# A change to a kernel

A Trainium2 kernel in raw Bass. Each change is traced through the code before it is run; then its result is given, and at the end why.

## The inputs

From the reference program:

~~~python
kernel_name = 'mk_adj_resnorm_d2_adj_r2_ad8b26'
_drawn_inputs = setup_inputs
def setup_inputs(seed: int=0):
    np.random.seed(seed)
    _w = jnp.asarray
    def _rec_inputs():
        import jax
        import jax.numpy as jnp
        _gk = jax.random.key(seed)
        x = -9.806e-05 + 1 * jax.random.normal(jax.random.fold_in(_gk, 1), (4096, 64), jnp.float32)
        _a = jax.random.bernoulli(jax.random.fold_in(_gk, 2), 0.000976562, (4096, 4096))
        _a = jnp.logical_or(_a, jnp.swapaxes(_a, -1, -2))
        _a = jnp.logical_or(_a, jnp.eye(4096, dtype=bool))
        adj = _a.astype(jnp.int32)
        return (x, adj)
    x, adj = _rec_inputs()
    def _L0_gnn_setup():
        import jax, jax.numpy as jnp
        import numpy as np
        ALPHA = 0.2
        NEG_BIG = -9000000000000000.0
        key = jax.random.key(seed)
        k1, k2, k3, k4, k5 = jax.random.split(key, 5)
        N, M, F_in, F_out = (4096, 4096, 64, 64)
        item_embs = jax.random.normal(k1, (N, F_in), dtype=jnp.float32)
        entity_embs = jax.random.normal(k2, (M, F_in), dtype=jnp.float32)
        adj = jax.random.randint(k3, (N, M), 0, 2, dtype=jnp.int32)
        W = jax.random.normal(k4, (F_in, F_out), dtype=jnp.float32)
        a = jax.random.normal(k5, (2 * F_out, 1), dtype=jnp.float32)
        return {'item_embs': item_embs, 'entity_embs': entity_embs, 'adj': adj, 'W': W, 'a': a}
    _L0_gnn_all = _L0_gnn_setup()
    _L0_gnn_in = {k: v for k, v in _L0_gnn_all.items() if k in ('entity_embs', 'W', 'a')}
    del _L0_gnn_all
    def _L1_gnn_setup():
        import jax, jax.numpy as jnp
        import numpy as np
        N = 6144
        IN_C = 64
        OUT_C = 64
        NEG_INF = -1000000000.0
        key = jax.random.key(seed)
        k1, k2, k3, k4 = jax.random.split(key, 4)
        x = jax.random.normal(k1, (N, IN_C), dtype=jnp.float32)
        edge_index = jax.random.randint(k2, (N, N), 0, 2, dtype=jnp.int32)
        weight_w = jax.random.normal(k3, (IN_C, OUT_C), dtype=jnp.float32) * (1.0 / np.sqrt(IN_C))
        weight_a = jax.random.normal(k4, (2 * OUT_C, 1), dtype=jnp.float32) * (1.0 / np.sqrt(OUT_C))
        bias = jnp.zeros((OUT_C,), dtype=jnp.float32)
        return {'x': x, 'edge_index': edge_index, 'weight_w': weight_w, 'weight_a': weight_a, 'bias': bias}
    _L1_gnn_all = _L1_gnn_setup()
    _L1_gnn_in = {k: v for k, v in _L1_gnn_all.items() if k in ('weight_w', 'weight_a', 'bias')}
    del _L1_gnn_all
    return {'x': x, 'adj': adj, 'L0_gnn_entity_embs': _L0_gnn_in['entity_embs'], 'L0_gnn_W': _L0_gnn_in['W'], 'L0_gnn_a': _L0_gnn_in['a'], 'L1_gnn_weight_w': _L1_gnn_in['weight_w'], 'L1_gnn_weight_a': _L1_gnn_in['weight_a'], 'L1_gnn_bias': _L1_gnn_in['bias']}
def setup_inputs(seed=0):
    import zlib
    import numpy as np
    out = dict(_drawn_inputs(seed))
    spreads = {'L1_gnn_bias': (0.0, 0.1)}
    factors = {}
    for name, (base, spread) in spreads.items():
        noise = np.random.default_rng([zlib.crc32(name.encode()), seed]).standard_normal(out[name].shape)
        drawn = base * np.exp(spread * noise) if base else spread * noise
        out[name] = jnp.asarray(drawn.astype(out[name].dtype))
    for name, factor in factors.items():
        out[name] = (out[name] * factor).astype(out[name].dtype)
    return out
~~~

## The kernel

This version passes the check below. Parts that the changes do not touch are left out, as marked.

~~~python
from contextlib import ExitStack
import concourse.bass as bass
from concourse import mybir
F32 = mybir.dt.float32
BF16 = mybir.dt.bfloat16
FP8 = mybir.dt.float8e4
I8 = mybir.dt.int8
I32 = mybir.dt.int32
ALU = mybir.AluOpType
ACT = mybir.ActivationFunctionType
AX = mybir.AxisListType
P = 128
ALPHAS = (0.2, 0.01)
LN_EPS = 1e-5
ONE_AS_INT8, HALF_AS_INT8 = 56.0, 48.0
MASK_MARGIN = 60.0
WIDTHS = ((4, 8, 8, 8, 4), (4, 8, 8, 8, 4))
SEEDS = ((22, 28, 28, 22, 4), (28, 18, 18, 10, 0))
def build(nc, x, adj, E, W0, a0, W1, a1, bias, out):
    N, F = x.shape
    F1 = F + 1
    G = 32
    JT = N // P
    chunks = [(l, sum(w[:c]), w[c]) for l, w in enumerate(WIDTHS) for c in range(len(w))]
    NCH = len(chunks)
    NC = len(WIDTHS[0])
    assert all(sum(w) == JT for w in WIDTHS)
    RT = max(max(w) for w in WIDTHS)
    CW = RT * P
    HALF = N // 2
    Q = 4
    QW = N // Q
    BY_ACT = WIDTHS[0][0] + WIDTHS[0][1]
    AHEAD = 2 * (WIDTHS[0][0] + 1)
    EARLY_J = 10
    SEED_AHEAD = 2
    LAG = 2
    SETUP_AT = 3
    GT = 4
    PB = 3
    ZB = 3
    BANK = 512
    FIRSTS = (0, NC)
    LASTS = (NC - 1, NCH - 1)
    u_scr = nc.dram_tensor("u_row_scratch", [N], BF16, kind="Internal").ap()
    s_scr = nc.dram_tensor("S_rows_scratch", [2, N], F32, kind="Internal").ap()
    with ExitStack() as ctx:
        def sb(name, shape, dt=F32):
            return ctx.enter_context(nc.sbuf_tensor(name, shape, dt))
        def sem(name):
            return ctx.enter_context(nc.semaphore(name))
        v = sb("v", [P, JT, N], FP8)
        v_bytes = v[:, :, :].bitcast(I8)
        adj_in = sb("adj_in", [P, 2, HALF], I32)
        u_row = sb("u_row", [P, N], BF16)
        S_row = sb("S_row", [P, 2, CW])
        Pm = sb("Pm", [P, PB, CW])
        VE = sb("VE", [P, JT, F])
        X = sb("X", [P, JT, F1])
        junk = sb("junk", [P, 2, 5 * N // 16], I8)
        D = sb("D", [P, 2, RT, P], BF16)
# ... lines 62 to 89 left out
        flag = sb("flag", [P, 2, RT])
# ... lines 91 to 94 left out
        ext = sb("ext", [P, 3])
        g3 = sb("g3", [P, 3])
        uoff = sb("uoff", [P, 2])
        tmin, halfR, Alo1, Alo2, Alo, K = (sb(n, [P, 1]) for n in ("tmin", "halfR", "Alo1", "Alo2", "Alo", "K"))
        tanh_bias = sb("tanh_bias", [P, 1])
        acol = sb("acol", [F, 4])
        prod = Pm[:, 0:2, :].rearrange("p a b -> p (a b)").rearrange("p (n f) -> p n f", f=F)
# ... lines 102 to 108 left out
        zps = ctx.enter_context(nc.psum_tensor("zps", [P, ZB, CW], F32))
        acc = ctx.enter_context(nc.psum_tensor("acc", [P, 2, BANK], F32))
        w_loaded, b_loaded, e_loaded, x_loaded = sem("w_loaded"), sem("b_loaded"), sem("e_loaded"), sem("x_loaded")
        adj_landed = [sem("adj_landed0"), sem("adj_landed1")]
        S_landed = [sem("S_landed0"), sem("S_landed1")]
        u_landed = [sem(f"u_landed{c}") for c in range(NC)]
        scr_written, out_written = sem("scr_written"), sem("out_written")
# ... lines 116 to 124 left out
        uS_ready, uS_turned, rows_saved = sem("uS_ready"), sem("uS_turned"), sem("rows_saved")
        colsum_done, tot_done, totrep_saved = sem("colsum_done"), sem("tot_done"), sem("totrep_saved")
        totW_done, totW_saved = sem("totW_done"), sem("totW_saved")
        tanh_done, compared, max_done, D_ready = sem("tanh_done"), sem("compared"), sem("max_done"), sem("D_ready")
        turned, z_done, exp_done, pv_done = sem("turned"), sem("z_done"), sem("exp_done"), sem("pv_done")
        seed_done = sem("seed_done")
        acc_saved, proj_done, o_saved = sem("acc_saved"), sem("proj_done"), sem("o_saved")
# ... lines 132 to 137 left out
        def layer(C):
            return chunks[C][0]
        def R(C):
            return chunks[C][2]
        def xcols(C):
            return slice(chunks[C][1], chunks[C][1] + chunks[C][2])
        def rows(C):
            return slice(chunks[C][1] * P, (chunks[C][1] + chunks[C][2]) * P)
        def written(event):
            return 32 * min(event, NC - 1) + 16 * (event == NC)
        def early(q):
            n = chunks[NC - 1][1]
            if q == Q - 1:
                return slice(n * P, N)
            return slice(q * n // (Q - 1) * P, (q + 1) * n // (Q - 1) * P)
        def u_of(q):
            return [c for c in range(NC) if early(q).start < rows(c).stop and rows(c).start < early(q).stop]
        users = []
        for C in range(NCH):
            for J in range(JT):
                if C in FIRSTS:
                    users += [("totals", layer(C))] * (J == 2) + [("totals W", layer(C))] * (J == 5)
                else:
                    users += [("sums", C - 1)] * (J == 4) + [("rows", C - 1)] * (J == 22 and layer(C) == 0)
                users += [("step", JT * C + J)]
            if C in LASTS:
                users += [("sums", C)]
# ... lines 165 to 167 left out
        def buf(what, number):
            return place[what, number] % ZB
        def wait_buf(eng, what, number):
            n = place[what, number]
            if n >= ZB:
                what, number = users[n - ZB]
                eng.wait_ge({"step": exp_done, "sums": o_saved, "rows": rows_saved, "totals": totrep_saved,
                             "totals W": totW_saved, "u": u_saved}[what],
                            {"rows": number + 2, "u": JT // GT + 1}.get(what, number + 1))
        seeded_steps = set()
        for C in range(NCH):
# ... lines 179 to 185 left out
        def seeded(k):
            return k in seeded_steps
        def seeds(k):
            return sum(seeded(i) for i in range(k))
        def wait_v(eng, H):
            if H < 2 * BY_ACT:
                eng.wait_ge(tanh_done, H + 1)
            else:
                eng.wait_ge(compared, H + 1 - 2 * BY_ACT)
        def wait_S(eng, C):
            if C < 2:
                eng.wait_ge(S_first_landed[C], 16)
            else:
                eng.wait_ge(S_landed[C % 2], 16 * (C // 2))
        def group_tiles(C):
            return 2 if R(C) > 4 else 1
        def pieces_before(C):
            return Q * sum(R(c) for c in range(C))
        def u_bank(g):
            z = g // 2 % 2 if g < JT // GT else buf("u", NC - 1)
            return zps[:, z, g % 2 * BANK:(g % 2 + 1) * BANK]
        def udiag(g):
            return D[:, g // 2 % 2, g % 2 * GT:(g % 2 + 1) * GT, :]
        def stored(C):
            return 16 * (C - NC + 1)
        def halves_at(C, J):
            if C + 1 >= NC:
                return []
            first, end = max(AHEAD, 2 * chunks[C + 1][1]), 2 * (chunks[C + 1][1] + R(C + 1))
            return [h for h in range(first, end) if (h - first) * 27 // (end - first) == J]
        def pieces_at(C, J):
            if C + 1 == NC:
                n = (Q - 2) * R(NC)
                return [(i, i % R(NC), i // R(NC)) for i in range(n) if EARLY_J + i * (JT - EARLY_J) // n == J]
            if C + 1 == NCH:
                return []
            n = Q * R(C + 1)
            return [(i, i // Q, i % Q) for i in range(n) if i * 29 // n + 1 == J]
        def chain(eng, sem_, count):
            def link(ins):
                count[0] += 1
                ins.then_inc(sem_, 1)
                eng.wait_ge(sem_, count[0])
            return link
        @block.sync
        def _(sp):
            def load_half(H):
                if H >= 2:
                    wait_v(sp, H - 2)
                sp.dma_start(adj_in[:, H % 2, :], adj[H // 2 * P:(H // 2 + 1) * P, H % 2 * HALF:(H % 2 + 1) * HALF])\
                    .then_inc(adj_landed[H % 2], 16)
            def load_S(C):
                if C >= 2:
                    sp.wait_ge(z_done, JT * (C - 1) - seeds(JT * (C - 1)))
                    sp.wait_ge(seed_done, seeds(JT * (C - 1)))
                sp.dma_start(S_row[:, C % 2, 0:R(C) * P], s_scr[layer(C):layer(C) + 1, rows(C)]
                             .broadcast_to([P, R(C) * P])).then_inc(S_landed[C % 2], 16)
            def store_rows(C):
                sp.wait_ge(rows_saved, C + 2)
                if C < NC - 1:
                    sp.dma_start(u_scr[rows(C)].rearrange("(n m) -> n m", m=P), rowsU[0:R(C), :])\
                        .then_inc(scr_written, 16)
                sp.dma_start(s_scr[1, rows(C)].rearrange("(n m) -> n m", m=P), rowsS[0:R(C), :])\
                    .then_inc(scr_written, 16)
# ... lines 250 to 252 left out
            def store_out(C):
                sp.wait_ge(new_done, C + 1)
                sp.dma_start(out[rows(C), :].rearrange("(r p) f -> p r f", p=P), tB[:, 0:R(C), :])\
                    .then_inc(out_written, 16)
            sp.dma_start(wraw[:, 0, :], W0).then_inc(w_loaded, 16)
            for k in range(2):
                sp.dma_start(acol[:, k:k + 1], a0[k * F:(k + 1) * F, :]).then_inc(w_loaded, 16)
            sp.dma_start(VE[:, :, :], E.rearrange("(n p) f -> p n f", p=P)).then_inc(e_loaded, 16)
            for H in range(AHEAD):
                load_half(H)
            for C in range(NCH):
                for J in range(JT):
                    for H in halves_at(C, J):
                        load_half(H)
                if C == NC - 1:
                    sp.wait_ge(max_done, pieces_before(NC))
                    sp.wait_ge(scr_written, written(NC - 2))
                    for c in range(NC - 2):
                        load_u(c)
# ... lines 272 to 275 left out
                    store_rows(NC - 1)
                    sp.wait_ge(scr_written, written(NC))
                    load_S(NC + 1)
                elif 1 <= C < NC:
                    store_rows(C - 1)
                    load_S(C + 1)
                elif NC < C < NCH - 1:
                    load_S(C + 1)
                if C > NC:
                    store_out(C - 1)
            store_out(NCH - 1)
            sp.wait_ge(out_written, stored(NCH - 1))
        def epilogue(eng, ns, link, C, sums=None, squares=None, inverse=None, scores=None):
            n = R(C)
            b3 = [P, n, F]
            xs = X[:, xcols(C), 0:F]
            h, tAf, tBf = o[:, 0:n, 0:F], tA[:, 0:n, 0:F], tB[:, 0:n, :]
            def per_row(t):
                return t.unsqueeze(2).broadcast_to(b3)
            def per_feature(t):
                return t.unsqueeze(1).broadcast_to(b3)
            eng.wait_ge(totW_saved, layer(C) + 1)
            eng.wait_ge(proj_done, C + 1)
            eng.wait_ge(D_ready, C + 1)
            link(ns.tensor_tensor(tA[:, 0:n, :], flag[:, C % 2, 0:n].unsqueeze(2).broadcast_to([P, n, F1]),
                                  totW[:, :].unsqueeze(1).broadcast_to([P, n, F1]), ALU.mult))
            eng.wait_ge(o_saved, C + 1)
            ns.tensor_tensor(o[:, 0:n, :], o[:, 0:n, :], tA[:, 0:n, :], ALU.add).then_inc(flag_added, 1)
            if C in LASTS:
                reciprocal(C)
            eng.wait_ge(rden_done, C + 1)
            link(ns.tensor_tensor(h, h, per_row(rden[:, 0:n]), ALU.mult))
            if C == 0:
                eng.wait_ge(x_loaded, 16)
            link(ns.tensor_tensor(tBf, h, xs, ALU.add))
            if layer(C) == 0:
                ns.tensor_scalar(tAf, tBf, 0.0, -3.0e38, ALU.min, ALU.max).then_inc(min_done, 1)
                eng.wait_ge(min_done, C + 1)
                link(ns.tensor_tensor(tBf, tBf, tAf, ALU.subtract))
                link(ns.tensor_tensor(tBf, tBf, xs, ALU.add))
                eng.wait_ge(elu_done, C + 1)
                link(ns.tensor_scalar(h, h, 1.0, -1.0, ALU.mult, ALU.add))
                ns.tensor_tensor(tBf, tBf, h, ALU.add).then_inc(y_done, 1)
            else:
                if C == NC:
                    eng.wait_ge(b_loaded, 16)
                ns.tensor_tensor(tBf, tBf, per_feature(bias_bc[:, :]), ALU.add).then_inc(y_done, 1)
            if C in LASTS:
                sums(C)
            eng.wait_ge(tot1_done, C + 1)
            link(ns.tensor_scalar(mean[:, 0:n], tot1[:, 0:n], -1.0 / F, 0.0, ALU.mult, ALU.add))
            link(ns.tensor_tensor(tBf, tBf, per_row(mean[:, 0:n]), ALU.add))
            ns.tensor_tensor(tAf, tBf, tBf, ALU.mult).then_inc(sq_done, 1)
            (squares if C in LASTS else inverse)(C)
            eng.wait_ge(rstd_done, C + 1)
            ns.tensor_tensor(xs if layer(C) == 0 else tBf, tBf, per_row(rstd[:, 0:n]), ALU.mult).then_inc(new_done, 1)
            if layer(C) == 0:
                eng.wait_ge(new_done, C + 1)
                ns.tensor_tensor(tAf, xs, per_feature(wbc[:, 2, :]), ALU.mult).then_inc(sprod_done, 1)
                ns.tensor_tensor(tBf, xs, per_feature(wbc[:, 3, :]), ALU.mult).then_inc(tprod_done, 1)
                if C in LASTS:
                    scores(C)
        def reciprocal(C):
            nc.vector.wait_ge(flag_added, C + 1)
            nc.vector.reciprocal(rden[:, 0:R(C)], o[:, 0:R(C), F]).then_inc(rden_done, 1)
        @block.gpsimd
        def _(pool):
            link = chain(pool, pool_chain, [0])
            g = nc.gpsimd
            g.memset(identf[:, :], 0.0).then_inc(ident_done, 1)
            g.memset(W1p[:, :], 0.0).then_inc(memsets, 1)
            g.memset(totW[:, F:F1], float(N)).then_inc(memsets, 1)
            g.memset(ones[:, :], 1.0).then_inc(memsets, 1)
            g.memset(onesb[:, :], 1.0).then_inc(memsets, 1)
            for tiles, byte, value in ((slice(0, BY_ACT), ONE_AS_INT8, 1.0), (slice(BY_ACT, JT), HALF_AS_INT8, 0.5)):
                g.memset(u_unit[:, tiles], 1.0 / byte).then_inc(memsets, 1)
                g.memset(g_unit[:, tiles], 1.0 / value).then_inc(memsets, 1)
            g.memset(mhalf[:, :], -0.5).then_inc(memsets, 1)
            g.memset(X[:, :, F:F1], 1.0).then_inc(memsets, 1)
            pool.wait_ge(ident_done, 1)
            g.affine_select(out=identf[:, :], in_=identf[:, :], compare_op=ALU.not_equal, fill=1.0,
                            base=0, pattern=[[-1, P]], channel_multiplier=1).then_inc(ident_done, 1)
            def inverse(C):
                pool.wait_ge(tot2_done, C + 1)
                link(g.tensor_scalar(var[:, 0:R(C)], tot2[:, 0:R(C)], 1.0 / F, LN_EPS, ALU.mult, ALU.add))
                g.tensor_tensor(rstd[:, 0:R(C)], var[:, 0:R(C)], mhalf[:, 0:R(C)], ALU.pow).then_inc(rstd_done, 1)
            def extremes(l):
                pool.wait_ge(ext_done, l + 1)
                g.partition_all_reduce(g3[:, :], ext[:, :], P, bass.bass_isa.ReduceOp.max).then_inc(g3_done, 1)
            pool.wait_ge(wbc_saved, 1)
            pool.wait_ge(x_loaded, 16)
            g.tensor_tensor(xprod, X[:, :, 0:F], wbc[:, 0, :].unsqueeze(1).broadcast_to([P, JT, F]), ALU.mult)\
                .then_inc(xprod_done, 1)
            extremes(0)
            pool.wait_ge(rows_saved, 1)
            pool.dma_start(s_scr[0, :].rearrange("(n m) -> n m", m=P), rowsS[:, :]).then_inc(S_first_written, 16)
            pool.wait_ge(S_first_written, 16)
            for C in range(2):
                pool.dma_start(S_row[:, C, 0:R(C) * P], s_scr[0:1, rows(C)].broadcast_to([P, R(C) * P]))\
                    .then_inc(S_first_landed[C], 16)
            pool.wait_ge(memsets, 5)
            pool.wait_ge(W1p_loaded, 48)
            for half in range(2):
                at, cols = slice(half * F, half * F + F - 1), slice(half * F1, half * F1 + F)
                link(g.tensor_tensor(W1p[at, cols], W1p[at, cols], W1_first[at, :], ALU.subtract))
            for half in range(2):
                g.tensor_copy(W1p[:, half * F1 + F:(half + 1) * F1], identf[:, (half + 1) * F - 1:(half + 1) * F])\
                    .then_inc(W1p_done, 1)
            for C in range(NCH):
                if C in LASTS:
                    inverse(C)
                else:
                    epilogue(pool, g, link, C, inverse=inverse)
                if C == NC - 1:
                    extremes(1)
        @block.scalar
        def _(act):
# ... lines 393 to 403 left out
            act.dma_start(bias_bc[:, :], bias.rearrange("(one f) -> one f", one=1).broadcast_to([P, F]))\
                .then_inc(b_loaded, 16)
            def convert(H):
                act.wait_ge(adj_landed[H % 2], 16 * (H // 2 + 1))
                a.activation(v[:, H // 2, H % 2 * HALF:(H % 2 + 1) * HALF], adj_in[:, H % 2, :], ACT.Tanh,
                             bias=tanh_bias[:, :], scale=40.0, saturate=False).then_inc(tanh_done, 1)
            def save_rows(C):
                act.wait_ge(uS_turned, C + 2)
                if C:
                    act.wait_ge(scr_written, written(C))
                else:
                    act.wait_ge(S_first_written, 16)
                if C < NC - 1:
                    a.activation(rowsU[0:R(C), :], zps[0:R(C), buf("rows", C), 0:P], ACT.Copy)
                a.activation(rowsS[0:R(C), :], zps[0:R(C), buf("rows", C), BANK:BANK + P], ACT.Copy)\
                    .then_inc(rows_saved, 1)
            def save_u(g, sl):
                act.wait_ge(uspread_done, g + 1)
                a.activation(u_row[:, sl], u_bank(g)[:, 0:sl.stop - sl.start], ACT.Copy).then_inc(u_saved, 1)
            def save_totals(l):
                act.wait_ge(tot_done, l + 1)
                a.activation(totrep, zps[0:F, buf("totals", l), 0:1].broadcast_to([F, P]), ACT.Copy)\
                    .then_inc(totrep_saved, 1)
            def save_totals_W(l):
                act.wait_ge(totW_done, l + 1)
                if l:
                    act.wait_ge(flag_added, NC)
                a.activation(totW[:, 0:F], zps[:, buf("totals W", l), 0:F], ACT.Copy)\
                    .then_inc(totW_saved, 1)
            def save_acc(C):
                act.wait_ge(pv_done, JT * (C + 1))
                if 1 <= C <= NC:
                    act.wait_ge(uS_ready, C + 1)
                if C > NC:
                    act.wait_ge(out_written, stored(C - 1))
                w, n = R(C) // 2 * P, group_tiles(C)
                sums = a.activation(acc_sums[:, 0:w], acc[:, 0, 0:w], ACT.Copy)
                if layer(C):
                    sums.then_inc(acc_saved, 1)
                    return
                groups = R(C) // n * G
                a.activation(acc_dens[0:groups, 0:n * P], acc[0:groups, 1, 0:n * P], ACT.Copy)\
                    .then_inc(acc_saved, 1)
            def save_o(C):
                act.wait_ge(proj_done, C + 1)
                if C:
                    act.wait_ge(new_done, C)
                h, n = R(C) // 2, group_tiles(C)
                groups = R(C) // n
                z = zps[:, buf("sums", C), :]
                if layer(C):
                    for s in range(2):
                        last = a.activation(o[:, s * h:(s + 1) * h, :], z[:, 0:h * 2 * P]
                                            .rearrange("p (r c) -> p r c", c=2 * P)[:, :, s * F1:(s + 1) * F1], ACT.Copy)
                    last.then_inc(o_saved, 1)
                    return
                for s in range(2):
                    a.activation(o[:, s * h:(s + 1) * h, 0:F], z[:, 0:h * P]
                                 .rearrange("p (r s f) -> p s r f", s=2, f=F)[:, s], ACT.Copy)
                a.activation(o[:, 0:R(C), F].rearrange("p (q r) -> p r q", r=n),
                             z[:, BANK:BANK + 4 * n].rearrange("p (r q) -> p r q", q=4)[:, :, 0:groups],
                             ACT.Copy).then_inc(o_saved, 1)
            def elu_exp(C):
                act.wait_ge(min_done, C + 1)
                a.activation(o[:, 0:R(C), 0:F], tA[:, 0:R(C), 0:F], ACT.Exp).then_inc(elu_done, 1)
            act.wait_ge(bias_set, 1)
            for H in range(SETUP_AT):
                convert(H)
            for g in range(JT // GT):
                save_u(g, slice(g * GT * P, (g + 1) * GT * P))
            for H in range(SETUP_AT, AHEAD):
                convert(H)
            for C in range(NCH):
                act.wait_ge(ebias_done, 3 * (layer(C) + 1))
                wait_S(act, C)
                for J in range(JT):
                    k = JT * C + J
                    if C not in FIRSTS:
                        if J == 2:
                            save_acc(C - 1)
                        if J == 5:
                            save_o(C - 1)
                        if J == 10 and layer(C) == 0:
                            elu_exp(C - 1)
                        if J == 23 and layer(C) == 0:
                            save_rows(C - 1)
                    elif J == 3:
                        save_totals(layer(C))
                    elif J == 6:
                        save_totals_W(layer(C))
                    for H in halves_at(C, J):
                        if H < 2 * BY_ACT:
                            convert(H)
                    for n in seeds_at.get(k, []):
                        wait_buf(act, "step", n)
                        a.activation(zps[:, buf("step", n), 0:R(C) * P], S_row[:, C % 2, 0:R(C) * P], ACT.Relu,
# ... lines 500 to 518 left out
        def _(dve):
# ... lines 520 to 542 left out
            def scalars(l):
# ... lines 544 to 553 left out
                link(d.tensor_scalar(tmin[:, :], g3[:, 1:2], -1.0, None, ALU.mult))
                if l == 0:
                    link(d.tensor_scalar(uoff[:, 0:1], g3[:, 1:2], 1.0, None, ALU.add))
                link(d.tensor_tensor(halfR[:, :], g3[:, 0:1], g3[:, 1:2], ALU.add))
                link(d.tensor_scalar(halfR[:, :], halfR[:, :], 0.5, MASK_MARGIN, ALU.mult, ALU.add))
                link(d.tensor_scalar(Alo1[:, :], g3[:, 2:3], -(1.0 - al), None, ALU.mult))
                link(d.scalar_tensor_tensor(Alo2[:, :], g3[:, 0:1], -al, Alo1[:, :], ALU.mult, ALU.add))
                link(d.scalar_tensor_tensor(Alo[:, :], g3[:, 0:1], -1.0, Alo2[:, :], ALU.mult, ALU.min))
                link(d.tensor_tensor(K[:, :], Alo[:, :], halfR[:, :], ALU.subtract))
                if l:
                    dve.wait_ge(exp_done, JT * NC)
                d.tensor_scalar(ntau_col[:, :], t_col[:, :], al - 1.0, None, ALU.mult).then_inc(ebias_done, 1)
                d.tensor_scalar(ebias[:, 0, :], t_col[:, :], al, K[:, 0:1], ALU.mult, ALU.add).then_inc(ebias_done, 1)
                d.tensor_scalar(ebias[:, 1, :], t_col[:, :], K[:, 0:1], None, ALU.add).then_inc(ebias_done, 1)
            def column_totals(l):
                V = (VE, X)[l]
                d.tensor_reduce(colsum, V[:, :, 0:F].rearrange("p n f -> p f n"), AX.X, ALU.add).then_inc(colsum_done, 1)
            def compare(H):
                dve.wait_ge(adj_landed[H % 2], 16 * (H // 2 + 1))
                d.tensor_scalar(v[:, H // 2, H % 2 * HALF:(H % 2 + 1) * HALF], adj_in[:, H % 2, :], 0.0, 0.5,
                                ALU.is_gt, ALU.subtract, saturate=False).then_inc(compared, 1)
            def row_max(C, n, r, q):
                at = pieces_before(C) + n
                rt = chunks[C][1] + r
                cols = slice(q * QW, (q + 1) * QW)
                if layer(C) == 0:
                    wait_v(dve, 2 * rt + q // 2)
                if C == 0:
                    dve.wait_ge(u_saved, (q + 1) * QW // (GT * P))
                if C == NC:
                    cols = early(q)
                    for c in u_of(q):
                        if c < NC - 1:
                            dve.wait_ge(u_landed[c], 16)
                        else:
                            dve.wait_ge(u_saved, JT // GT + 1)
                if at >= 2:
                    dve.wait_ge(max_done, at - 1)
                d.tensor_tensor_reduce(out=junk[:, at % 2, 0:cols.stop - cols.start],
                                       in0=v_bytes[:, rt, cols], in1=u_row[:, cols], scale=1.0, scalar=-3.0e38,
                                       op0=ALU.mult, op1=ALU.max, accum_out=um[:, r, q:q + 1]).then_inc(max_done, 1)
            def diagonals(C):
# ... lines 596 to 606 left out
                if C >= 2:
                    dve.wait_ge(flag_added, C - 1)
                    dve.wait_ge(turned, JT * (C - 1))
                link(d.tensor_scalar(flag[:, C % 2, 0:n], um8_, 0.0, 1.0, ALU.is_lt, ALU.mult))
                for r in range(n):
                    last = d.tensor_scalar(D[:, C % 2, r, :], identb[:, :], g8[:, r:r + 1], None, ALU.mult)
                last.then_inc(D_ready, 1)
            def spread_u(g, u, n):
                if g >= GT:
# ... lines 616 to 618 left out
            def sums(C):
                dve.wait_ge(y_done, C + 1)
                d.tensor_reduce(tot1[:, 0:R(C)], tB[:, 0:R(C), :], AX.X, ALU.add).then_inc(tot1_done, 1)
            def squares(C):
                dve.wait_ge(sq_done, C + 1)
                d.tensor_reduce(tot2[:, 0:R(C)], tA[:, 0:R(C), 0:F], AX.X, ALU.add).then_inc(tot2_done, 1)
            def scores(C):
                xc = xcols(C)
                dve.wait_ge(sprod_done, C + 1)
                link(d.tensor_reduce(s_col[:, xc], tA[:, 0:R(C), 0:F], AX.X, ALU.add))
                dve.wait_ge(tprod_done, C + 1)
                link(d.tensor_reduce(t_col[:, xc], tB[:, 0:R(C), :], AX.X, ALU.add))
                dve.wait_ge(uS_turned, C + 1)
                d.tensor_scalar(uS[:, 0, 0:R(C)], t_col[:, xc], uoff[:, 1:2], None, ALU.add)
                d.tensor_scalar(uS[:, 1, 0:R(C)], s_col[:, xc], -(1.0 - ALPHAS[1]), None, ALU.mult)\
                    .then_inc(uS_ready, 1)
# ... lines 635 to 647 left out
            for C in range(NCH):
                wait_S(dve, C)
                nxt = C + 1
                for J in range(JT):
                    k = JT * C + J
                    if C not in FIRSTS:
                        if J == 7:
                            reciprocal(C - 1)
                        if J == 13:
                            sums(C - 1)
                        if J == 17:
                            squares(C - 1)
                        if J == 21 and layer(C) == 0:
                            scores(C - 1)
                    if not seeded(k):
                        dve.wait_ge(turned, k + 1)
                        z = zps[:, buf("step", k), 0:R(C) * P]
                        d.scalar_tensor_tensor(z, S_row[:, C % 2, 0:R(C) * P], tau_col[:, J:J + 1], z,
                                               ALU.max, ALU.add).then_inc(z_done, 1)
                    if J == 1 and C in FIRSTS:
                        column_totals(layer(C))
                    for H in halves_at(C, J):
                        if H >= 2 * BY_ACT:
                            compare(H)
                    for n, r, q in pieces_at(C, J):
                        row_max(nxt, n, r, q)
                    if J == JT - 2 and nxt < NCH and nxt != NC:
# ... lines 675 to 688 left out
        def _(pe):
# ... lines 690 to 701 left out
            def turn_rows(C):
                pe.wait_ge(uS_ready, C + 2)
                wait_buf(pe, "rows", C)
                z, n = buf("rows", C), R(C)
                if C < NC - 1:
                    t.transpose(zps[0:n, z, 0:P], uS[:, 0, 0:n], identf[:, :])
                t.transpose(zps[0:n, z, BANK:BANK + P], uS[:, 1, 0:n], identf[:, :]).then_inc(uS_turned, 1)
# ... lines 709 to 716 left out
            def totals(l):
                pe.wait_ge(colsum_done, l + 1)
                wait_buf(pe, "totals", l)
                t.matmul(zps[0:F, buf("totals", l), 0:1], colsum, ones[:, 0:1], start=True, stop=True)\
                    .then_inc(tot_done, 1)
# ... lines 722 to 726 left out
            def project(C):
                pe.wait_ge(acc_saved, C + 1)
                wait_buf(pe, "sums", C)
                z = buf("sums", C)
                if layer(C):
                    pe.wait_ge(W1p_done, 2)
                    for r in range(R(C) // 2):
                        last = t.matmul(zps[:, z, r * 2 * P:r * 2 * P + 2 * F1], acc_sums[:, r * P:(r + 1) * P],
                                        W1p[:, :], start=True, stop=True)
                    last.then_inc(proj_done, 1)
                    return
                for r in range(R(C) // 2):
                    t.matmul(zps[:, z, r * P:(r + 1) * P], acc_sums[:, r * P:(r + 1) * P],
                             identf[:, :], start=True, stop=True)
                n, groups = group_tiles(C), R(C) // group_tiles(C)
                for r in range(n):
                    last = t.matmul(zps[:, z, BANK + r * 4:BANK + r * 4 + groups],
                                    acc_dens[0:groups * G, r * P:(r + 1) * P], pick[0:groups * G, 0:groups],
                                    start=True, stop=True)
                last.then_inc(proj_done, 1)
            def product(k):
                C, J = k // JT, k % JT
# ... lines 749 to 754 left out
                V, w = (VE[:, J, :], X[:, J, 1:F1])[layer(C)], R(C) // 2 * P
                first, end = J == 0, J == JT - 1
                for s in range(2):
                    last = t.matmul(acc[s * F:(s + 1) * F, 0, 0:w], V, Pm[:, k % PB, s * w:(s + 1) * w],
                                    start=first, stop=end)
                if layer(C):
                    last.then_inc(pv_done, 1)
                    return
                w = group_tiles(C) * P
# ... lines 764 to 777 left out
            for C in range(NCH):
                pe.wait_ge(D_ready, C + 1)
                for J in range(JT):
                    k = JT * C + J
                    if C not in FIRSTS:
                        if J == 4:
                            project(C - 1)
                        if J == 22 and layer(C) == 0:
                            turn_rows(C - 1)
                    elif J == 2:
                        totals(layer(C))
# ... lines 789 to 809 left out
_INS = ["x", "adj", "L0_gnn_entity_embs", "L0_gnn_W", "L0_gnn_a", "L1_gnn_weight_w", "L1_gnn_weight_a", "L1_gnn_bias"]
def kernel(**inputs):
    import numpy as _np
    import concourse.bacc as _bacc
    from concourse.bass_utils import run_bass_kernel_spmd as _run
    nc = _bacc.Bacc("TRN2", target_bir_lowering=False, num_devices=1)
    arrays, args = {}, []
    for name in _INS:
        a = _np.ascontiguousarray(inputs[name])
        arrays[f"in_{name}"] = a
        args.append(nc.dram_tensor(f"in_{name}", a.shape, mybir.dt.from_np(a.dtype), kind="ExternalInput").ap())
    out = nc.dram_tensor("out", inputs["x"].shape, F32, kind="ExternalOutput").ap()
# ... lines 822 to 825 left out
~~~

## The check

Each version is built for the chip and then run in the instruction-level simulator with its race detector on. The run must end, and the outputs must be finite and agree with the reference within bounds. A version can fail by a data race, a semaphore race, a deadlock, NaN or inf, wrong values, a read of memory that it has not written, or a refusal by the build. The simulator fills memory that was never written with NaN and refuses most reads of bytes that still belong to an earlier tile. The race detector takes semaphore waits and drains, with what follows from them, as order. Queue order serves between TensorE's matmuls and transposes, except in the row-tile case below; on another engine it does not order a compute instruction's write after an earlier compute instruction's read, whatever the distance. It also counts as data races, when nothing orders them, two engines on one PSUM bank and 32-partition quadrant, reads included; two matmuls from different row tiles of one tiling mode into one bank and quadrant; and two Pool instructions in which different Q7 cores both read or both write the same 16 partitions, the cores being counted from each operand's start partition. A wait on an engine's compute instruction covers its earlier compute instructions. Most reads of SBUF or PSUM bytes last written under another tensor's name are refused, padding included.

## Change 1, to the kernel above

~~~diff
--- before.py
+++ after.py
@@ -1,4 +1,5 @@
 from contextlib import ExitStack
+from itertools import islice
 import concourse.bass as bass
 from concourse import mybir
 F32 = mybir.dt.float32
@@ -12,10 +13,11 @@
 P = 128
 ALPHAS = (0.2, 0.01)
 LN_EPS = 1e-5
-ONE_AS_INT8, HALF_AS_INT8 = 56.0, 48.0
-MASK_MARGIN = 60.0
+ONE_AS_INT8 = 56.0
+FP8_OF_BYTE_1 = 2.0 ** -9
+MASK_MARGIN = 120.0
 WIDTHS = ((4, 8, 8, 8, 4), (4, 8, 8, 8, 4))
-SEEDS = ((22, 28, 28, 22, 4), (28, 18, 18, 10, 0))
+SEEDS = ((29, 20, 20, 12, 4), (28, 20, 21, 10, 0))
 def build(nc, x, adj, E, W0, a0, W1, a1, bias, out):
     N, F = x.shape
     F1 = F + 1
@@ -30,15 +32,17 @@
     HALF = N // 2
     Q = 4
     QW = N // Q
-    BY_ACT = WIDTHS[0][0] + WIDTHS[0][1]
-    AHEAD = 2 * (WIDTHS[0][0] + 1)
+    BY_ACT = WIDTHS[0][0]
+    PRE = (0, 10, 10, 4)
     EARLY_J = 10
+    SOON, LATE = (7, 10, 13, 17, 21, 22, 23), (12, 14, 18, 23, 27, 28, 29)
     SEED_AHEAD = 2
     LAG = 2
     SETUP_AT = 3
     GT = 4
     PB = 3
     ZB = 3
+    AB = 3
     BANK = 512
     FIRSTS = (0, NC)
     LASTS = (NC - 1, NCH - 1)
@@ -51,7 +55,7 @@
             return ctx.enter_context(nc.semaphore(name))
         v = sb("v", [P, JT, N], FP8)
         v_bytes = v[:, :, :].bitcast(I8)
-        adj_in = sb("adj_in", [P, 2, HALF], I32)
+        adj_in = sb("adj_in", [P, AB, HALF], I32)
         u_row = sb("u_row", [P, N], BF16)
         S_row = sb("S_row", [P, 2, CW])
         Pm = sb("Pm", [P, PB, CW])
@@ -95,7 +99,7 @@
         ext = sb("ext", [P, 3])
         g3 = sb("g3", [P, 3])
         uoff = sb("uoff", [P, 2])
-        tmin, halfR, Alo1, Alo2, Alo, K = (sb(n, [P, 1]) for n in ("tmin", "halfR", "Alo1", "Alo2", "Alo", "K"))
+        tmin, fullR, Alo1, Alo2, Alo, K = (sb(n, [P, 1]) for n in ("tmin", "fullR", "Alo1", "Alo2", "Alo", "K"))
         tanh_bias = sb("tanh_bias", [P, 1])
         acol = sb("acol", [F, 4])
         prod = Pm[:, 0:2, :].rearrange("p a b -> p (a b)").rearrange("p (n f) -> p n f", f=F)
@@ -109,7 +113,7 @@
         zps = ctx.enter_context(nc.psum_tensor("zps", [P, ZB, CW], F32))
         acc = ctx.enter_context(nc.psum_tensor("acc", [P, 2, BANK], F32))
         w_loaded, b_loaded, e_loaded, x_loaded = sem("w_loaded"), sem("b_loaded"), sem("e_loaded"), sem("x_loaded")
-        adj_landed = [sem("adj_landed0"), sem("adj_landed1")]
+        adj_landed = [sem(f"adj_landed{b}") for b in range(AB)]
         S_landed = [sem("S_landed0"), sem("S_landed1")]
         u_landed = [sem(f"u_landed{c}") for c in range(NC)]
         scr_written, out_written = sem("scr_written"), sem("out_written")
@@ -125,7 +129,7 @@
         uS_ready, uS_turned, rows_saved = sem("uS_ready"), sem("uS_turned"), sem("rows_saved")
         colsum_done, tot_done, totrep_saved = sem("colsum_done"), sem("tot_done"), sem("totrep_saved")
         totW_done, totW_saved = sem("totW_done"), sem("totW_saved")
-        tanh_done, compared, max_done, D_ready = sem("tanh_done"), sem("compared"), sem("max_done"), sem("D_ready")
+        tanh_done, clamped, max_done, D_ready = sem("tanh_done"), sem("clamped"), sem("max_done"), sem("D_ready")
         turned, z_done, exp_done, pv_done = sem("turned"), sem("z_done"), sem("exp_done"), sem("pv_done")
         seed_done = sem("seed_done")
         acc_saved, proj_done, o_saved = sem("acc_saved"), sem("proj_done"), sem("o_saved")
@@ -152,13 +156,15 @@
             return slice(q * n // (Q - 1) * P, (q + 1) * n // (Q - 1) * P)
         def u_of(q):
             return [c for c in range(NC) if early(q).start < rows(c).stop and rows(c).start < early(q).stop]
+        def epilogue_at(C):
+            return LATE if 1 <= C < NC - 1 else SOON
         users = []
         for C in range(NCH):
             for J in range(JT):
                 if C in FIRSTS:
                     users += [("totals", layer(C))] * (J == 2) + [("totals W", layer(C))] * (J == 5)
                 else:
-                    users += [("sums", C - 1)] * (J == 4) + [("rows", C - 1)] * (J == 22 and layer(C) == 0)
+                    users += [("sums", C - 1)] * (J == 4) + [("rows", C - 1)] * (J == epilogue_at(C)[5] and layer(C) == 0)
                 users += [("step", JT * C + J)]
             if C in LASTS:
                 users += [("sums", C)]
@@ -191,7 +197,7 @@
             if H < 2 * BY_ACT:
                 eng.wait_ge(tanh_done, H + 1)
             else:
-                eng.wait_ge(compared, H + 1 - 2 * BY_ACT)
+                eng.wait_ge(clamped, H + 1 - 2 * BY_ACT)
         def wait_S(eng, C):
             if C < 2:
                 eng.wait_ge(S_first_landed[C], 16)
@@ -208,11 +214,8 @@
             return D[:, g // 2 % 2, g % 2 * GT:(g % 2 + 1) * GT, :]
         def stored(C):
             return 16 * (C - NC + 1)
-        def halves_at(C, J):
-            if C + 1 >= NC:
-                return []
-            first, end = max(AHEAD, 2 * chunks[C + 1][1]), 2 * (chunks[C + 1][1] + R(C + 1))
-            return [h for h in range(first, end) if (h - first) * 27 // (end - first) == J]
+        def halves_of(C):
+            return range(2 * chunks[C][1], 2 * (chunks[C][1] + R(C)))
         def pieces_at(C, J):
             if C + 1 == NC:
                 n = (Q - 2) * R(NC)
@@ -230,10 +233,10 @@
         @block.sync
         def _(sp):
             def load_half(H):
-                if H >= 2:
-                    wait_v(sp, H - 2)
-                sp.dma_start(adj_in[:, H % 2, :], adj[H // 2 * P:(H // 2 + 1) * P, H % 2 * HALF:(H % 2 + 1) * HALF])\
-                    .then_inc(adj_landed[H % 2], 16)
+                if H >= AB:
+                    wait_v(sp, H - AB)
+                sp.dma_start(adj_in[:, H % AB, :], adj[H // 2 * P:(H // 2 + 1) * P, H % 2 * HALF:(H % 2 + 1) * HALF])\
+                    .then_inc(adj_landed[H % AB], 16)
             def load_S(C):
                 if C >= 2:
                     sp.wait_ge(z_done, JT * (C - 1) - seeds(JT * (C - 1)))
@@ -258,11 +261,13 @@
             for k in range(2):
                 sp.dma_start(acol[:, k:k + 1], a0[k * F:(k + 1) * F, :]).then_inc(w_loaded, 16)
             sp.dma_start(VE[:, :, :], E.rearrange("(n p) f -> p n f", p=P)).then_inc(e_loaded, 16)
-            for H in range(AHEAD):
+            for H in range(2 * (WIDTHS[0][0] + WIDTHS[0][1])):
                 load_half(H)
             for C in range(NCH):
-                for J in range(JT):
-                    for H in halves_at(C, J):
+                if 1 <= C < NC - 1:
+                    for H in halves_of(C + 1):
+                        if H == 2 * chunks[C + 1][1] + 6:
+                            load_S(C + 1)
                         load_half(H)
                 if C == NC - 1:
                     sp.wait_ge(max_done, pieces_before(NC))
@@ -278,14 +283,13 @@
                     load_S(NC + 1)
                 elif 1 <= C < NC:
                     store_rows(C - 1)
-                    load_S(C + 1)
                 elif NC < C < NCH - 1:
                     load_S(C + 1)
                 if C > NC:
                     store_out(C - 1)
             store_out(NCH - 1)
             sp.wait_ge(out_written, stored(NCH - 1))
-        def epilogue(eng, ns, link, C, sums=None, squares=None, inverse=None, scores=None):
+        def epilogue(eng, ns, link, C, sums=None, squares=None, inverse=None, scores=None, between=None):
             n = R(C)
             b3 = [P, n, F]
             xs = X[:, xcols(C), 0:F]
@@ -303,6 +307,8 @@
             ns.tensor_tensor(o[:, 0:n, :], o[:, 0:n, :], tA[:, 0:n, :], ALU.add).then_inc(flag_added, 1)
             if C in LASTS:
                 reciprocal(C)
+            if between:
+                between()
             eng.wait_ge(rden_done, C + 1)
             link(ns.tensor_tensor(h, h, per_row(rden[:, 0:n]), ALU.mult))
             if C == 0:
@@ -310,6 +316,8 @@
             link(ns.tensor_tensor(tBf, h, xs, ALU.add))
             if layer(C) == 0:
                 ns.tensor_scalar(tAf, tBf, 0.0, -3.0e38, ALU.min, ALU.max).then_inc(min_done, 1)
+                if between:
+                    between()
                 eng.wait_ge(min_done, C + 1)
                 link(ns.tensor_tensor(tBf, tBf, tAf, ALU.subtract))
                 link(ns.tensor_tensor(tBf, tBf, xs, ALU.add))
@@ -322,10 +330,14 @@
                 ns.tensor_tensor(tBf, tBf, per_feature(bias_bc[:, :]), ALU.add).then_inc(y_done, 1)
             if C in LASTS:
                 sums(C)
+            if between:
+                between()
             eng.wait_ge(tot1_done, C + 1)
             link(ns.tensor_scalar(mean[:, 0:n], tot1[:, 0:n], -1.0 / F, 0.0, ALU.mult, ALU.add))
             link(ns.tensor_tensor(tBf, tBf, per_row(mean[:, 0:n]), ALU.add))
             ns.tensor_tensor(tAf, tBf, tBf, ALU.mult).then_inc(sq_done, 1)
+            if between:
+                between()
             (squares if C in LASTS else inverse)(C)
             eng.wait_ge(rstd_done, C + 1)
             ns.tensor_tensor(xs if layer(C) == 0 else tBf, tBf, per_row(rstd[:, 0:n]), ALU.mult).then_inc(new_done, 1)
@@ -347,7 +359,7 @@
             g.memset(totW[:, F:F1], float(N)).then_inc(memsets, 1)
             g.memset(ones[:, :], 1.0).then_inc(memsets, 1)
             g.memset(onesb[:, :], 1.0).then_inc(memsets, 1)
-            for tiles, byte, value in ((slice(0, BY_ACT), ONE_AS_INT8, 1.0), (slice(BY_ACT, JT), HALF_AS_INT8, 0.5)):
+            for tiles, byte, value in ((slice(0, BY_ACT), ONE_AS_INT8, 1.0), (slice(BY_ACT, JT), 1.0, FP8_OF_BYTE_1)):
                 g.memset(u_unit[:, tiles], 1.0 / byte).then_inc(memsets, 1)
                 g.memset(g_unit[:, tiles], 1.0 / value).then_inc(memsets, 1)
             g.memset(mhalf[:, :], -0.5).then_inc(memsets, 1)
@@ -381,9 +393,22 @@
             for half in range(2):
                 g.tensor_copy(W1p[:, half * F1 + F:(half + 1) * F1], identf[:, (half + 1) * F - 1:(half + 1) * F])\
                     .then_inc(W1p_done, 1)
+            def clamp(H):
+                pool.wait_ge(adj_landed[H % AB], 16 * (H // AB + 1))
+                g.tensor_scalar(v_bytes[:, H // 2, H % 2 * HALF:(H % 2 + 1) * HALF], adj_in[:, H % AB, :], 1.0, 0.0,
+                                ALU.min, ALU.max).then_inc(clamped, 1)
+            for H in halves_of(1):
+                clamp(H)
             for C in range(NCH):
                 if C in LASTS:
                     inverse(C)
+                elif C + 2 < NC:
+                    todo = iter(halves_of(C + 2))
+                    for H in islice(todo, PRE[C + 1]):
+                        clamp(H)
+                    epilogue(pool, g, link, C, inverse=inverse, between=lambda: clamp(next(todo)))
+                    for H in todo:
+                        clamp(H)
                 else:
                     epilogue(pool, g, link, C, inverse=inverse)
                 if C == NC - 1:
@@ -404,8 +429,8 @@
             act.dma_start(bias_bc[:, :], bias.rearrange("(one f) -> one f", one=1).broadcast_to([P, F]))\
                 .then_inc(b_loaded, 16)
             def convert(H):
-                act.wait_ge(adj_landed[H % 2], 16 * (H // 2 + 1))
-                a.activation(v[:, H // 2, H % 2 * HALF:(H % 2 + 1) * HALF], adj_in[:, H % 2, :], ACT.Tanh,
+                act.wait_ge(adj_landed[H % AB], 16 * (H // AB + 1))
+                a.activation(v[:, H // 2, H % 2 * HALF:(H % 2 + 1) * HALF], adj_in[:, H % AB, :], ACT.Tanh,
                              bias=tanh_bias[:, :], scale=40.0, saturate=False).then_inc(tanh_done, 1)
             def save_rows(C):
                 act.wait_ge(uS_turned, C + 2)
@@ -471,7 +496,7 @@
                 convert(H)
             for g in range(JT // GT):
                 save_u(g, slice(g * GT * P, (g + 1) * GT * P))
-            for H in range(SETUP_AT, AHEAD):
+            for H in range(SETUP_AT, 2 * BY_ACT):
                 convert(H)
             for C in range(NCH):
                 act.wait_ge(ebias_done, 3 * (layer(C) + 1))
@@ -483,17 +508,14 @@
                             save_acc(C - 1)
                         if J == 5:
                             save_o(C - 1)
-                        if J == 10 and layer(C) == 0:
+                        if J == epilogue_at(C)[1] and layer(C) == 0:
                             elu_exp(C - 1)
-                        if J == 23 and layer(C) == 0:
+                        if J == epilogue_at(C)[6] and layer(C) == 0:
                             save_rows(C - 1)
                     elif J == 3:
                         save_totals(layer(C))
                     elif J == 6:
                         save_totals_W(layer(C))
-                    for H in halves_at(C, J):
-                        if H < 2 * BY_ACT:
-                            convert(H)
                     for n in seeds_at.get(k, []):
                         wait_buf(act, "step", n)
                         a.activation(zps[:, buf("step", n), 0:R(C) * P], S_row[:, C % 2, 0:R(C) * P], ACT.Relu,
@@ -554,12 +576,12 @@
                 link(d.tensor_scalar(tmin[:, :], g3[:, 1:2], -1.0, None, ALU.mult))
                 if l == 0:
                     link(d.tensor_scalar(uoff[:, 0:1], g3[:, 1:2], 1.0, None, ALU.add))
-                link(d.tensor_tensor(halfR[:, :], g3[:, 0:1], g3[:, 1:2], ALU.add))
-                link(d.tensor_scalar(halfR[:, :], halfR[:, :], 0.5, MASK_MARGIN, ALU.mult, ALU.add))
+                link(d.tensor_tensor(fullR[:, :], g3[:, 0:1], g3[:, 1:2], ALU.add))
+                link(d.tensor_scalar(fullR[:, :], fullR[:, :], MASK_MARGIN, None, ALU.add))
                 link(d.tensor_scalar(Alo1[:, :], g3[:, 2:3], -(1.0 - al), None, ALU.mult))
                 link(d.scalar_tensor_tensor(Alo2[:, :], g3[:, 0:1], -al, Alo1[:, :], ALU.mult, ALU.add))
                 link(d.scalar_tensor_tensor(Alo[:, :], g3[:, 0:1], -1.0, Alo2[:, :], ALU.mult, ALU.min))
-                link(d.tensor_tensor(K[:, :], Alo[:, :], halfR[:, :], ALU.subtract))
+                link(d.tensor_tensor(K[:, :], Alo[:, :], fullR[:, :], ALU.subtract))
                 if l:
                     dve.wait_ge(exp_done, JT * NC)
                 d.tensor_scalar(ntau_col[:, :], t_col[:, :], al - 1.0, None, ALU.mult).then_inc(ebias_done, 1)
@@ -568,10 +590,6 @@
             def column_totals(l):
                 V = (VE, X)[l]
                 d.tensor_reduce(colsum, V[:, :, 0:F].rearrange("p n f -> p f n"), AX.X, ALU.add).then_inc(colsum_done, 1)
-            def compare(H):
-                dve.wait_ge(adj_landed[H % 2], 16 * (H // 2 + 1))
-                d.tensor_scalar(v[:, H // 2, H % 2 * HALF:(H % 2 + 1) * HALF], adj_in[:, H % 2, :], 0.0, 0.5,
-                                ALU.is_gt, ALU.subtract, saturate=False).then_inc(compared, 1)
             def row_max(C, n, r, q):
                 at = pieces_before(C) + n
                 rt = chunks[C][1] + r
@@ -607,7 +625,7 @@
                 if C >= 2:
                     dve.wait_ge(flag_added, C - 1)
                     dve.wait_ge(turned, JT * (C - 1))
-                link(d.tensor_scalar(flag[:, C % 2, 0:n], um8_, 0.0, 1.0, ALU.is_lt, ALU.mult))
+                link(d.tensor_scalar(flag[:, C % 2, 0:n], um8_, 0.5, 1.0, ALU.is_lt, ALU.mult))
                 for r in range(n):
                     last = d.tensor_scalar(D[:, C % 2, r, :], identb[:, :], g8[:, r:r + 1], None, ALU.mult)
                 last.then_inc(D_ready, 1)
@@ -651,13 +669,13 @@
                 for J in range(JT):
                     k = JT * C + J
                     if C not in FIRSTS:
-                        if J == 7:
+                        if J == epilogue_at(C)[0]:
                             reciprocal(C - 1)
-                        if J == 13:
+                        if J == epilogue_at(C)[2]:
                             sums(C - 1)
-                        if J == 17:
+                        if J == epilogue_at(C)[3]:
                             squares(C - 1)
-                        if J == 21 and layer(C) == 0:
+                        if J == epilogue_at(C)[4] and layer(C) == 0:
                             scores(C - 1)
                     if not seeded(k):
                         dve.wait_ge(turned, k + 1)
@@ -666,9 +684,6 @@
                                                ALU.max, ALU.add).then_inc(z_done, 1)
                     if J == 1 and C in FIRSTS:
                         column_totals(layer(C))
-                    for H in halves_at(C, J):
-                        if H >= 2 * BY_ACT:
-                            compare(H)
                     for n, r, q in pieces_at(C, J):
                         row_max(nxt, n, r, q)
                     if J == JT - 2 and nxt < NCH and nxt != NC:
@@ -755,8 +770,9 @@
                 V, w = (VE[:, J, :], X[:, J, 1:F1])[layer(C)], R(C) // 2 * P
                 first, end = J == 0, J == JT - 1
                 for s in range(2):
-                    last = t.matmul(acc[s * F:(s + 1) * F, 0, 0:w], V, Pm[:, k % PB, s * w:(s + 1) * w],
-                                    start=first, stop=end)
+                    for f in range(0, F, G):
+                        last = t.matmul(acc[s * F + f:s * F + f + G, 0, 0:w], V[:, f:f + G],
+                                        Pm[:, k % PB, s * w:(s + 1) * w], start=first, stop=end)
                 if layer(C):
                     last.then_inc(pv_done, 1)
                     return
@@ -782,7 +798,7 @@
                     if C not in FIRSTS:
                         if J == 4:
                             project(C - 1)
-                        if J == 22 and layer(C) == 0:
+                        if J == epilogue_at(C)[5] and layer(C) == 0:
                             turn_rows(C - 1)
                     elif J == 2:
                         totals(layer(C))
@@ -812,7 +828,7 @@
     import numpy as _np
     import concourse.bacc as _bacc
     from concourse.bass_utils import run_bass_kernel_spmd as _run
-    nc = _bacc.Bacc("TRN2", target_bir_lowering=False, num_devices=1)
+    nc = _bacc.Bacc("TRN2", target_bir_lowering=False, num_devices=1, dynamic_dma_scratch_size=4096)
     arrays, args = {}, []
     for name in _INS:
         a = _np.ascontiguousarray(inputs[name])
~~~

### Trace

1. The diff in order.
- Imports: `islice`.
- Constants: byte 1 replaces the byte of 0.5, `FP8_OF_BYTE_1 = 2**-9`, margin 60→120, new `SEEDS`.
- `BY_ACT` 12→4; `AHEAD` removed; `PRE`, `SOON`, `LATE` and `AB = 3` added.
- `adj_in` has three slots and `adj_landed` three semaphores; `halfR` becomes `fullR`, `compared` becomes `clamped`.
- `epilogue_at` sets the J of `users` "rows" and of the ACT, DVE and PE epilogue calls; `halves_of` replaces `halves_at`.
- SP: `load_half` by `H % AB`, 24 loads up front, the rest per chunk, `load_S(C+1)` among them.
- `epilogue` gets `between`; Pool gets `clamp`, replacing DVE's `compare`.
- `scalars` uses the full range; the flag threshold becomes 0.5.
- `product` splits each 64-column output into two of 32; DMA scratch becomes 4096.

2. Space. `adj_in` grows by 2048*4 = 8192 bytes per partition. Visible large tensors afterwards: v 131072, adj_in 24576, u_row 8192, S_row 8192, Pm 12288, VE 8192, X 8320, junk 2560, D 4096 = 207488. Against a 16 KiB carveout, the limit was about 212,800 and the old visible sum 199296, so everything else fits in about 13,500. If the argument sets the carveout, the new limit is about 225,100, leaving about 17,600. It fits. The Pool DMAs are three, of at most 128 partition rows each, with waits between the first and the others. How the scratch is counted is not printed.

3. Slots of `adj_in`. Load H waits `wait_v(sp, H - 3)` and increments `adj_landed[H % 3]`; the consumer waits `16 * (H // 3 + 1)`. H=0,1,2 want 16; H=3 wants 32 on semaphore 0, issued only after `tanh_done` ≥ 1. H=11 waits for H=8: `clamped` ≥ 1. H=63 (slot 0) wants 352 and waits for H=60: `clamped` ≥ 53. Only one load per semaphore is in flight, so neither an early partial count nor a slot overwrite can occur.

4. Order of clamps. Pool does 8..23, then 24..39 in C=0, 40..55 in C=1, 56..63 in C=2: ascending, 56 in all, so `H + 1 - 8` names the right one. ACT converts 0..2, then 3..7. With `PRE`: C=0 takes 10, four `between` calls (34..37), then 38, 39. C=1 likewise. C=2 takes 56..59 and the four calls consume 60..63 exactly, so no `StopIteration`. The lambda is used before `todo` is rebound. C=3 fails `C + 2 < NC` and has no `between`.

5. Does SP deadlock with Pool at the start? Up-front load 23 waits for clamp 20. Pool first passes `extremes(0)`, `rows_saved` ≥ 1, the S DMAs and `W1p_loaded`; in the printed lines none follows an SP step after the first loads. Clamps 8..23 then drain the loads.

6. Does chunk 1 lock up? SP at C=1 loads 24..29, then `load_S(2)` waits for all of chunk 0. Chunk 0 needs ACT tiles, and DVE's `row_max` for chunk 1 needs 8..23, already clamped. Loads 30..33 follow and Pool enters `epilogue(0)`. DVE in chunk 1: reciprocal at J=12 needs `flag_added`, Pool being past clamp 33. `row_max` of half 34 (i=20) is at J=19; clamp 34 follows `flag_added`. Half 35 (i=22) at J=20; half 36 (i=24) at J=22, clamp 36 after `y_done`, which needs ACT's exp at J=14. Half 37 (i=26) at J=24, clamp after `sq_done`, which needs `sums` at J=18. Half 38 at J=26 and 39 at J=28 come after the epilogue, which needs `squares` at J=23. Every need precedes its waiter.

7. Chunks 2 and 3. Loads 40.. follow `store_rows(0)`, which needs ACT's `save_rows` at J=29 of chunk 1; that needs scores at J=27 and PE at J=28. `load_S(3)` at H=46 waits for chunk 1 to end; Pool's clamp 46 is needed first at chunk 2 J=11. Closed. `load_S(4)` at H=62 waits for chunk 2; clamp 62 is needed at chunk 3 J=22. For chunk 4, `row_max` of 60 is at J=15, 61 at 19, 62 at 22, 63 at 26, each behind reciprocal 12, exp 14, sums 18. No cycle.

8. Does moving `load_S(2)` ahead of `store_rows(0)` lose the order after the Pool write of `s_scr[0]`? The old order came through `rows_saved`. Ordered. The overwritten `S_row` slot is covered by `z_done` and `seed_done`.

9. Are `tA`/`tB` reused while late scores still read them? `epilogue(1)` waits `proj_done` ≥ 2; PE waits `acc_saved` 2; ACT waited `uS_ready` ≥ 2, incremented at the end of `scores(0)`. Closed.

10. PSUM rotation: `users` and PE use the same `epilogue_at(C)[5]`, and ACT saves at the next J. Seed placement itself, and what it makes of "rows" moving from 22 to 28, is in omitted lines; "sums" at 4 with its save at 5 has the same spacing.

11. Values. Pool writes 0/1 bytes; as fp8, byte 1 is 2^-9 and `g_unit` is 512, an exact power of two. An edge contributes g and a non-edge 0. The old pair gave ±g with 0.5*R + 60; now R + 120: the same gap. `K` subtracts `fullR`, so an edge's total stays consistent if the row term uses `K` (diagonals is partly left out). If tanh gives ±1 on the first four tiles, non-edges get -g, masked even more. Rounding of g in bf16 `D` is common to a row and cancels in the softmax. `u` is at least about 1 on a neighbour, so 0.5 separates an empty row (0 or below). Whether the PE keeps an fp8 subnormal, the Trainium skill does not say.

12. Pool's `tensor_scalar` reads int32 and writes int8, both SBUF at partition 0, 128 rows: each core stays on its own partitions. `v_bytes` is a bitcast of `v`, the same tensor. DVE reads after `wait_v`; PE reads after `D_ready`, which follows `max_done`. Closed.

13. `product`: outputs at partitions 0, 32, 64, 96, each one quadrant, `start` clearing only its bank and quadrant. The Trainium skill's TensorE page lists 96 as a legal column start. K is 128 in all, so there is a single row tile; MATMULs complete in order, so `last` covers the four.

14. Weighing: no fault found. The riskiest new access is Pool's `clamp` into `v` beside the three-slot loads; `wait_v(sp, H - AB)` and the `clamped` wait in `wait_v` close it. What remains is the subnormal byte, the smaller DMA scratch and the hidden seed placement. The forecast is a pass.

Verdict before the run: it passes the check (chance of passing: 77 in 100).

### Result

The version passed the check. It also gave the right result on a Trainium2 chip.

## Why change 1 passed

A near version deadlocked:

~~~text
DeadlockException: Deadlock detected!
simulate(): machine quiescent with 52 timeline(s) still parked — deadlock:
  core 0 I-1111: parked on SemWait { wait: SyncWait { sync_type: semaphore, id: 151, ant_name: Some("z_done"), wait_mode: sem_ge_imm, wait_value: Some(26), wait_reg: None }, receive_overhead_ns: 4 }
  core 0 I-173: parked on SemWait { wait: SyncWait { sync_type: semaphore, id: 147, ant_name: Some("clamped"), wait_mode: sem_ge_imm, wait_value: Some(45), wait_reg: None }, receive_overhead_ns: 0 }
[cut]
~~~

From that version to this one:

~~~diff
--- before.py
+++ after.py
@@ -34,5 +34,5 @@
     QW = N // Q
     BY_ACT = WIDTHS[0][0]
-    PRE = (0, 10, 8, 4)
+    PRE = (0, 10, 10, 4)
     EARLY_J = 10
     SOON, LATE = (7, 10, 13, 17, 21, 22, 23), (12, 14, 18, 23, 27, 28, 29)
@@ -266,6 +266,7 @@
             for C in range(NCH):
                 if 1 <= C < NC - 1:
-                    load_S(C + 1)
                     for H in halves_of(C + 1):
+                        if H == 2 * chunks[C + 1][1] + 6:
+                            load_S(C + 1)
                         load_half(H)
                 if C == NC - 1:
~~~

The most fragile place is Pool's clamping inside `epilogue(1)` while DVE runs chunk 2. `pieces_at` puts `row_max` of half 52 (i = 24) at J = 24*29//32+1 = 22, waiting `clamped` ≥ 52+1-8 = 45. `squares(1)` comes later on DVE, at J = 23, and Pool's `inverse(1)` waits for its `tot2_done`.

With `PRE = (0, 10, 10, 4)`, Pool clamps 40..49 first and 50..53 through the four `between()` calls. Clamp 52 follows `y_done`; clamp 53 precedes the wait in `inverse`, and is needed at J = 24. Halves 54 and 55 are needed at J = 26 and 28, after `squares`.

The near version had 8. Pool then clamped 40..47, and 48..51 between; 52 came only after the epilogue. DVE stops at J = 22 for 52, and Pool stops for `squares` at J = 23: a cycle. The message's `clamped` 45 is exactly half 52. Its text does not name engines; SP's load of half 55 waits for the same value, so I-173 may be either. The wait for `z_done` 26 likely is a later consumer behind the stalled DVE.

The other differing hunk, `load_S`, closes no such cycle; its effect alone is not run. The deciding rule, in-order issue behind a blocked wait, follows from the code's own queues, and the message confirms it.

The trace in hindsight. Step 6 decided it: it lined up clamps 34..39 with J = 19, 20, 22, 24, 26 and 28 against `squares` at 23. Chunk 2 has the same shape, but step 7 never recounted halves 50..55, where the near version broke; step 4 says only "C=1 likewise".

Step 7 is false in "each behind reciprocal 12, exp 14, sums 18": clamp 60, needed at J = 15, follows only `flag_added`; 61 follows the reciprocal, 62 the exp, 63 the sums.

Steps 2, 10 and 11 left the scratch size, hidden seed placement and subnormal byte open. The pass settles space and placement; the right result on the chip settles the byte there.

To carry over. When work that one queue needs is spread between another queue's waits, check for every chunk that each item is issued before the first wait whose producer sits behind the consumer of that item.
